# A change to a kernel

A Trainium2 kernel in raw Bass. Each change is traced through the code before it is run; then its result is given, and at the end why.

## The inputs

From the reference program:

~~~python
kernel_name = 'mk_gnn_preln_d2_gnn_r8_6cdd21'
~~~

The reference program's inputs, by name, type and shape:

~~~text
x: float32 [6250, 128]
src: int32 [206250]
dst: int32 [206250]
L0_gnn_W1: float32 [128, 128]
L0_gnn_b1: float32 [128]
L0_gnn_W2: float32 [128, 128]
L0_gnn_b2: float32 [128]
L0_gnn_ln1_g: float32 [128]
L0_gnn_ln1_b: float32 [128]
L0_gnn_ln2_g: float32 [128]
L0_gnn_ln2_b: float32 [128]
L0_gnn_ei_w1: float32 [256, 64]
L0_gnn_ei_b1: float32 [64]
L0_gnn_ei_w2: float32 [64, 64]
L0_gnn_ei_b2: float32 [64]
L0_gnn_eu_w1: float32 [320, 128]
L0_gnn_eu_b1: float32 [128]
L0_gnn_eu_w2: float32 [128, 64]
L0_gnn_eu_b2: float32 [64]
L0_gnn_lne_g: float32 [64]
L0_gnn_lne_b: float32 [64]
L0_gnn_ew_w: float32 [64, 1]
L0_gnn_ew_b: float32 [1]
L1_gnn_W: float32 [256, 128]
L1_gnn_b: float32 [128]
~~~

## The kernel

This version passes the check below. Parts that the changes do not touch are left out, as marked.

~~~python
import concourse.bass as bass
from concourse import mybir
from contextlib import ExitStack
F32 = mybir.dt.float32
I32 = mybir.dt.int32
BF16 = mybir.dt.bfloat16
F16 = mybir.dt.float16
ALU = mybir.AluOpType
ACT = mybir.ActivationFunctionType
AXX = mybir.AxisListType.X
ds = bass.ds
SP = mybir.EngineType.SP
DVE = mybir.EngineType.DVE
POOL = mybir.EngineType.Pool
def build(nc, x, src, dst, W1, b1, W2, b2, ln1_g, ln1_b, ln2_g, ln2_b, ei_w1, ei_b1, ei_w2, ei_b2,
          eu_w1, eu_b1, eu_w2, eu_b2, lne_g, lne_b, ew_w, ew_b, L1_W, L1_b, out):
    P = 128
    N, D = x.shape
    E = src.shape[0]
    NT = -(-N // P)
    NPAD = NT * P
    FULL = N // NT
    REST = N - FULL * NT
    SUB = 4
    GE = SUB * P
    U = 4
# ... lines 27 to 30 left out
    WIN = 32
    MAXR = N // WIN + 1
    NALL = NPAD + WIN
# ... lines 34 to 37 left out
    CW = 11
# ... lines 39 to 43 left out
    CELLS = NT * CW
    CN = CG * CW
    QG = G * GE // CGE
    assert SUB * SW == P and STEPS % 2 == 1 and SUB * HT <= 512
# ... lines 48 to 53 stand in the diff
    LN_EPS = 1e-5
    def done(i):
        return i + 1 + CREDIT
    ctx = ExitStack()
    with ctx:
        sb = lambda n, s, d=F32: ctx.enter_context(nc.sbuf_tensor(n, s, d))
        sem = lambda n: ctx.enter_context(nc.semaphore(n))
        dram = lambda n, s, d=F32: nc.dram_tensor(n, s, d, kind="Internal").ap()
        rel_d = dram("rel_d", (EPAD,))
        span_d = dram("span_d", (G,), I32)
        base_d = dram("base_d", (G,), I32)
        deg_d = dram("deg_d", (2, NPAD))
        srcp_d = dram("srcp_d", (EPAD,), BF16)
        kept_d = dram("kept_d", (G, P, SUB * D))
        cbase_d = dram("cbase_d", (QG,), I32)
        cspan_d = dram("cspan_d", (QG,), I32)
# ... lines 70 to 78 stand in the diff
        area = counts_sb[:, NT * D:2 * NT * D]
        counts = counts_sb[:, :].bitcast(BF16).rearrange("p (b t n) -> p b t n", b=2, t=NT)
        big = area[:, :].rearrange("p (t d) -> p t d", d=D)
        rows_first = counts_sb[:, 0:2 * U * SUB * (ED + D)].rearrange("p (s u j f) -> p s u j f", s=2, u=U, j=SUB)
        rows_again = counts_sb[:, 0:2 * U * SUB * (PR + D)].rearrange("p (s u j f) -> p s u j f", s=2, u=U, j=SUB)
        assert 2 * U * SUB * (ED + D) <= NT * D and 2 * U * SUB * (PR + D) <= 2 * NT * D and WE <= P
# ... lines 85 to 101 left out
        pieces = sb("pieces", [P, 3 * NT * D // 2 + 2 * 2 * (P + CELLS + 1) // 2])
# ... lines 103 to 108 left out
        o6 = GE
# ... lines 110 to 115 left out
        parts = pieces[:, o6:o6 + 2 * U * D].rearrange("p (s f) -> p s f", s=2)
        o6 += 2 * U * D
        folded = pieces[:, o6:o6 + 2 * U * SW].rearrange("p (s w) -> p s w", s=2)
        o6 += 2 * U * SW
        junk = pieces[:, o6:o6 + U * SUB * HT].rearrange("p (j t) -> p j t", j=U * SUB)
        o6 += U * SUB * HT
# ... lines 122 to 128 stand in the diff
        s_off = sb("s_off", [P, 1])
        wd = sb("wd", [P, U * SUB])
        wr = sb("wr", [P, U * SUB])
        acc = sb("acc", [P, NALL])
        rel = sb("rel", [P, K])
        ew = sb("ew", [P, K])
        rawz = sb("rawz", [P, K])
        tmpb = sb("tmpb", [P, K])
        idx = sb("idx", [P, 2, U * SUB], I32)
        o_idx = 3 * NT * D // 2 - K
        idx_all = pieces[:, o_idx:o_idx + K].bitcast(I32)
# ... lines 140 to 146 stand in the diff
        zw16 = sb("zw16", [P, U * SUB])
        zl16 = sb("zl16", [P, U * SUB])
# ... lines 149 to 151 left out
        tT = pieces[:, o5:o5 + U * GE].rearrange("p (u e) -> p u e", u=U)
        o5 += U * GE
        te = pieces[:, o9:o9 + 2 * SUB * ED].rearrange("p (s j f) -> p s j f", s=2, j=SUB)
# ... lines 155 to 161 stand in the diff
        staged_sums = sb("staged_sums", [P, 2, CN])
        iota_row0 = sb("iota_row0", [P, WIN])
        iota_row = sb("iota_row", [P, WIN])
        iota_i = sb("iota_i", [P, WIN], I32)
# ... lines 166 to 171 stand in the diff
        s1 = sb("s1", [P, NT])
        s2 = sb("s2", [P, NT])
# ... lines 174 to 203 left out
        pb = lambda n: ctx.enter_context(nc.psum_tensor(n, [P, 512], F32))
        pt = [pb("pt0"), pb("pt1")]
        pu = [pb("pu0"), pb("pu1")]
        pz = [pb("pz0"), pb("pz1")]
        pd = [pb("pd0"), pb("pd1")]
        s_load = sem("loaded")
        s_store = sem("stored")
# ... lines 211 to 216 left out
        s_win = [[sem(f"window_in{s}_{u}") for u in range(U)] for s in range(2)]
        s_hotT = sem("hotT_ready")
        s_hot = sem("hot_ready")
        s_t = sem("t_done")
# ... lines 221 to 248 left out
        s_consts = sem("constants_made")
# ... lines 250 to 261 left out
        s_tab = sem("table_tiles_ready")
# ... lines 263 to 273 left out
        s_split = sem("third_piece_made")
        s_code = sem("codes_made")
        s_upper = sem("upper_half_marked")
        s_stats2 = sem("x_statistics")
        s_var2 = sem("x_variance")
# ... lines 279 to 291 stand in the diff
            nc.gpsimd.sem_clear(range(all_sems[0].num, all_sems[0].num + len(all_sems)))
            nc.all_engine_barrier()
        def chain(eng, sm):
            n = [0]
            def link(ins):
                n[0] += 1
                ins.then_inc(sm, 1)
                eng.wait_ge(sm, n[0])
# ... lines 300 to 305 left out
        TB = GE // P
        CHUNKS = [(c * TB, min(TB, NT - c * TB)) for c in range(-(-NT // TB))]
        NC = len(CHUNKS)
        PIECES = [(0, 3 * TB), (3 * TB, 6 * TB), (6 * TB, 9 * TB), (9 * TB, NT)]
        piece_of = lambda t: min(t // (3 * TB), 3)
        LAST_OF = [3, 6, 9, NC]
# ... lines 312 to 317 left out
        ROUND = 1.5 * 2.0 ** 23
# ... lines 319 to 343 left out
        zeros = stage[0:WIN, :, :].rearrange("p s d -> p (s d)")
# ... lines 345 to 358 left out
        with nc.Block() as block:
            @block.gpsimd
            def _(pool):
# ... lines 362 to 371 left out
                nc.gpsimd.iota(iota_i[:, :], pattern=[[1, WIN]], base=0, channel_multiplier=0).then_inc(s_pool, 1)
                nc.gpsimd.iota(iota_c[:, :], pattern=[[0, 1]], base=-ED, channel_multiplier=1).then_inc(s_pool, 1)
                nc.gpsimd.iota(cells_i, pattern=[[1, CELLS + 1]], base=1, channel_multiplier=0).then_inc(s_pool, 1)
                nc.gpsimd.iota(parts_i, pattern=[[1, P]], base=0, channel_multiplier=0).then_inc(s_pool, 1)
                nc.gpsimd.iota(sw_i, pattern=[[1, SW], [0, U * SUB]], base=0, channel_multiplier=0).then_inc(s_pool, 1)
# ... lines 377 to 382 stand in the diff
                def rows_in(rows_i, given, s_):
                    m = GP // 16 * 16
# ... lines 385 to 390 left out
                for k, (a, b) in enumerate(PIECES):
                    x_parts(sp, x, a, b, s_x[k], True)
# ... lines 393 to 400 stand in the diff
                sp.dma_start(rel_d.rearrange("(p e) -> p e", p=GP), gdst).then_inc(s_store, 16)
                sp.wait_ge(s_relq, 6 + QS)
                sp.dma_start(cbase_d.rearrange("(p q) -> p q", p=GP), cint[:, 0:QS]).then_inc(s_store, 16)
# ... lines 404 to 407 left out
                rows_of = lambda d_: d_.rearrange("(p t) f -> p t f", t=NT)
                for k, (a, b) in enumerate(PIECES):
                    sp.wait_ge(s_norm, LAST_OF[k])
# ... lines 411 to 422 stand in the diff
                    act.dma_start(d_, s_).then_inc(s_weights, 16)
                load(w_pq[:, 0:ED], ei_w1[0:D, :])
# ... lines 425 to 437 left out
                def root(k):
                    a, b = PIECES[k]
                    act.wait_ge(s_var, 4 * k + 4)
                    nc.scalar.activation(var[:, a:b], var[:, a:b], ACT.Sqrt, bias=eps_ln[:, 0:1]).then_inc(s_sqrt, 1)
                def normalize(c):
                    a, n = CHUNKS[c]
                    act.wait_ge(s_scaled, 2 * piece_of(a) + 2)
                    for t in range(a, a + n):
                        last = nc.scalar.activation(h_sb[:, t, :], x_sb[:, t, :], ACT.Relu,
                                                    bias=shift0[:, t:t + 1], scale=rstd[:, t:t + 1])
                    last.then_inc(s_norm, 1)
                def fetch(c):
# ... lines 450 to 453 left out
                    nc.scalar.activation(turned[:, c % 2, 0:n * P], pt[c % 2][:, 0:n * P], ACT.Copy).then_inc(s_turned, 1)
# ... lines 455 to 479 left out
            def _(pe):
# ... lines 481 to 488 left out
                def project(c):
                    a, n = CHUNKS[c]
                    pe.wait_ge(s_turned, c + 1)
                    if c >= 2:
                        pe.wait_ge(s_tab, c - 1)
# ... lines 494 to 517 left out
                nc.tensor.transpose(pd[0][0:ED, 256:256 + P], wv[:, 0:ED], ident[:, :]).then_inc(s_t, 1)
# ... lines 519 to 527 left out
                mm(pd[1][:, 140:142], ones[:, :], prod[:, :]).then_inc(s_t, 1)
            @block.vector
            def _(dve):
# ... lines 531 to 538 left out
                nc.vector.tensor_copy(sw_ids.rearrange("p w c -> p (w c)"), sw_i).then_inc(s_consts, 1)
                nc.vector.tensor_scalar(neg_p[0:HP, :], iota_c[0:HP, :], float(ED), -1.0, ALU.add, ALU.mult)
                nc.vector.tensor_scalar(neg_p[HP:P, :], iota_c[HP:P, :], float(ED - HP), -1.0, ALU.add, ALU.mult)
# ... lines 542 to 547 stand in the diff
                v = gdst.rearrange("p (u e) -> p u e", u=U)
                rel_link(nc.vector.tensor_reduce(gmin, v, axis=AXX, op=ALU.min))
                rel_link(nc.vector.tensor_reduce(gmax, v, axis=AXX, op=ALU.max))
                for u in range(U):
                    rel_link(nc.vector.tensor_scalar(v[:, u, :], v[:, u, :], gmin[:, u:u + 1], None, ALU.subtract))
                rel_link(nc.vector.tensor_tensor(gmax, gmax, gmin, ALU.subtract))
# ... lines 554 to 578 left out
                def biased(c):
                    a, n = CHUNKS[c]
                    dve.wait_ge(s_proj, c + 1)
                    nc.vector.tensor_tensor(big[:, a:a + n, :], pu[c % 2][:, 0:n * P].rearrange("p (t f) -> p t f", f=P),
                                            pq_bias[:, :].unsqueeze(1).broadcast_to([P, n, P]), ALU.add).then_inc(s_tab, 1)
# ... lines 584 to 588 left out
                dve.wait_ge(s_consts, 1)
# ... lines 590 to 630 left out
                nc.vector.tensor_tensor(lvec[:, 3:4], lvec[:, 0:1], lvec[:, 2:3], ALU.mult).then_inc(s_dve, 1)
# ... lines 632 to 637 left out
                dve.wait_ge(s_t, 1)
# ... lines 639 to 641 left out
                dve.wait_ge(s_t, 2)
# ... lines 643 to 666 left out
        def reset_windows(clear_weights=False, clear_rows=0):
            with nc.Block() as block:
# ... lines 669 to 671 left out
                    sp.wait_ge(s_load, 16)
                @block.vector
# ... lines 674 to 679 stand in the diff
                    if clear_rows:
                        nc.vector.memset(acc[0:clear_rows, 0:NPAD], 0.0)
            end_stage()
# ... lines 683 to 688 stand in the diff
            sp.dma_start(kept_d[ds(it * U + u, 1), :, :].rearrange("o p (j d) -> (o p) j d", d=D),
                         rows[:, par, u, :, keep:keep + D]).then_inc(s_keep[par][u], 16)
        def gather_rows(pool, rows, table, width, free):
            def step(it, par, k, first):
# ... lines 693 to 696 left out
                nc.gpsimd.tensor_copy(idx[:, par, :], idx_all[:, ds(it * U * SUB, U * SUB)]).then_inc(s_idx, 1)
# ... lines 698 to 716 left out
        def bases_of(eng, it):
            return nc.values_load_multi_w_load_instructions(
                base_sb[0:1, ds(it * U, U)], engines=(eng,), min_val=0, max_val=NALL - WIN)[1]
# ... lines 720 to 727 stand in the diff
                def _(sp):
                    def windows_of(it, par, k, u, firsts):
# ... lines 730 to 738 stand in the diff
                            windows_of(it, par, 0, u, firsts)
                    def step(it, par, k):
                        firsts = bases_of(SP, it + 1)
                        for u in range(U):
                            keep_rows(sp, rows, it - 1, 1 - par, k - 1 + par, u, width)
                            sp.wait_ge(used, done((it - 1) * U + u))
                            windows_of(it + 1, 1 - par, k + par, u, firsts)
                    first_windows(0, 0)
                    first_windows(1, 1)
# ... lines 748 to 754 stand in the diff
                    step(STEPS - 2, 1, STEPS // 2 - 1)
                    for u in range(U):
                        keep_rows(sp, rows, STEPS - 2, 1, STEPS // 2 - 1, u, width)
# ... lines 758 to 764 stand in the diff
                @block.gpsimd
                def _(pool):
                    gather_rows(pool, rows, gtab, width + D, used)
                @block.vector
# ... lines 769 to 778 stand in the diff
                        if update:
                            dve.wait_ge(s_z, done(i))
                            z = pz[u % 2][:, 0:SUB * (ED + 1)].rearrange("p (j f) -> p j f", f=ED + 1)
# ... lines 782 to 784 left out
                        else:
# ... lines 786 to 788 left out
                            nc.vector.tensor_tensor(te[:, u % 2, :, :], rows[:, par, u, :, 0:ED], q, ALU.add
                                                    ).then_inc(s_t, 1)
                            dve.wait_ge(s_t, done(i))
                            nc.vector.scalar_tensor_tensor(te[:, u % 2, :, :].rearrange("p j f -> p (j f)"),
                                                           te[:, u % 2, :, :].rearrange("p j f -> p (j f)"), 0.0,
                                                           wl4[:, :, :].rearrange("p j f -> p (j f)"),
                                                           ALU.max, ALU.mult).then_inc(s_relu, 1)
# ... lines 796 to 799 left out
                    def link(it, k, ins):
                        ins.then_inc(s_dve, 1)
                        dve.wait_ge(s_dve, it * LINKS + k)
# ... lines 803 to 819 left out
                    def hot_of(it):
                        dve.wait_ge(s_sum, done(it * U - 1))
                        nc.vector.tensor_tensor(
                            hot[:, :, :], iota_row[:, :].unsqueeze(2).broadcast_to([P, WIN, U * SUB]),
                            rel[:, ds(it * U * SUB, U * SUB)].unsqueeze(1).broadcast_to([P, WIN, U * SUB]),
                            ALU.is_equal).then_inc(s_hot, 1)
# ... lines 826 to 836 left out
                    def step(it, par, k, behind, last):
                        if behind > 1:
                            keep_weights(it - 2)
                            firsts = bases_of(DVE, it - 2)
                        for u in range(U):
# ... lines 842 to 851 left out
                            if behind > 0 and update and u == 1:
                                scale(it - 1)
                        if update:
                            variance(it)
                    for s_ in (s_zcp, s_hot, s_kept, s_acc) + ((s_hotT,) if update else (s_t, s_relu)):
                        dve.sem_inc(s_, CREDIT)
# ... lines 858 to 864 stand in the diff
                    step(1, 1, 0, 1, False)
                    with dve.Fori(0, (STEPS - 3) // 2) as q:
# ... lines 867 to 869 left out
                    if update:
                        scale(STEPS - 1)
                    for it in (STEPS - 2, STEPS - 1):
                        keep_weights(it)
                        firsts = bases_of(DVE, it)
# ... lines 875 to 879 left out
                def _(pe):
                    def t_of(it, par, k, u):
# ... lines 882 to 890 left out
                        for j in range(SUB):
                            nc.tensor.matmul(pu[u % 2][:, j * P:(j + 1) * P], rows[:, par, u, j, ED:PR],
                                             ident[:, :], start=(j == 0), stop=False, is_transpose=True,
# ... lines 894 to 905 stand in the diff
                        pe.wait_ge(s_urelu if update else s_relu, done(i))
                        pe.wait_ge(s_zcp, done(i - 2))
                        for j in range(SUB):
                            if update:
                                o = pz[u % 2][:, j * (ED + 1):(j + 1) * (ED + 1)]
                                nc.tensor.matmul(o, tT[0:WE, u, j * P:(j + 1) * P], wz[0:WE, :], start=True, stop=False)
# ... lines 912 to 927 left out
                    def q_of(it, par, k, u):
                        i = it * U + u
                        pe.wait_ge(s_hotT, done(i))
                        pe.wait_ge(s_zcp, done(i - 2))
# ... lines 932 to 939 stand in the diff
                            if not update:
                                q_of(it, par, k, u)
# ... lines 942 to 968 left out
                def _(act):
                    for s_ in (s_sig,) + ((s_relu, s_urelu) if update else (s_hotT, s_sq)):
# ... lines 971 to 984 stand in the diff
                        nc.scalar.activation(v16[:, :], v16[:, :], ACT.Sqrt, bias=eps_ln[:, 0:1]).then_inc(s_sqrt, 1)
                    def weights_of(it):
                        if update:
# ... lines 988 to 992 left out
                        nc.scalar.activation(wts[:, :, :, 0], zl16[:, :].rearrange("p (u j) -> p u j", u=U),
                                             ACT.Sigmoid, bias=(zb if update else ewl)[:, 0:1],
                                             scale=-1.0 if update else 1.0).then_inc(s_sig, 1)
                    def relus(it, u):
                        i = it * U + u
                        act.wait_ge(s_t, done(i))
# ... lines 999 to 1002 left out
                        nc.scalar.activation(uT[:, u % 2, :], pu[u % 2][:, :], ACT.Relu,
                                             bias=eub1[:, 0:1]).then_inc(s_urelu, 1)
# ... lines 1005 to 1041 left out
        def sum_kept_round(x_again=False):
# ... lines 1043 to 1058 left out
            with nc.Block() as block:
                @block.sync
                def _(sp):
                    def load(it, par):
                        for q in range(PAIRS):
                            sp.wait_ge(s_sq, done(it * PAIRS + q - 2 * PAIRS))
                            for h in range(2):
                                sp.dma_start(srcp_row[h * HP:(h + 1) * HP, par * PAIRS + q, :],
                                             srcp_d[ds((it * U + 2 * q + h) * GE, GE)].rearrange("(o e) -> o e", o=1)
                                             .broadcast_to([HP, GE])).then_inc(s_win[par][q], 16)
# ... lines 1069 to 1084 left out
                def _(act):
# ... lines 1086 to 1088 left out
                    def one_hots(it, par, k):
                        for q in range(PAIRS):
                            n = it * PAIRS + q
                            slot = par * PAIRS + q
                            act.wait_ge(s_win[par][q], 32 * (k + 1))
                            act.wait_ge(s_oh, done(n - 1))
                            nc.scalar.activation(dist, srcp_row[:, slot, :], ACT.Square,
                                                 bias=neg_p[:, 0:1]).then_inc(s_sq, 1)
                            act.wait_ge(s_sq, done(n))
                            act.wait_ge(s_look, looked_to(2 * (n - 2 * PAIRS) + 1))
                            nc.scalar.activation(hotp[:, slot, :], dist, ACT.Relu,
                                                 bias=1.0, scale=-1.0).then_inc(s_oh, 1)
# ... lines 1101 to 1167 left out
                def _(dve):
# ... lines 1169 to 1172 left out
                    def window_hits(it):
                        dve.wait_ge(s_hot, done(it - 1))
                        nc.vector.tensor_tensor(win_hit, sw_ids,
                                                rel_h[:, ds(it * NS, NS)].unsqueeze(1).broadcast_to([P, SW, NS]),
                                                ALU.is_equal).then_inc(s_hit, 1)
# ... lines 1178 to 1187 left out
                    def weigh(it):
                        dve.wait_ge(s_pick, done(it * U + U - 1))
                        nc.vector.tensor_tensor(wr[:, :], wd[:, :], ew[:, ds(it * NS, NS)], ALU.mult).then_inc(s_w, 1)
                    def hot_of(it, par):
# ... lines 1192 to 1194 left out
                        nc.vector.tensor_tensor(hotw[:, par, :, :], win_hit,
                                                wr[:, :].unsqueeze(1).broadcast_to([P, SW, NS]),
                                                ALU.mult).then_inc(s_hot, 1)
# ... lines 1198 to 1205 left out
                def _(pool):
# ... lines 1207 to 1209 left out
                    def step(it, par, k, before, left):
                        pool.wait_ge(s_staged, done(it))
                        firsts = bases_of(POOL, it)
# ... lines 1213 to 1226 left out
        def count_round():
# ... lines 1228 to 1230 left out
            with nc.Block() as block:
# ... lines 1232 to 1286 left out
                def _(act):
# ... lines 1288 to 1297 left out
                    def stage_sums(b, par):
                        act.wait_ge(s_prod, done(b))
                        act.wait_ge(s_acc, done((b - 2) * CG + CG - 1 + CG))
                        nc.scalar.activation(staged_sums[:, par, :], pz[par][:, 0:CN], ACT.Copy).then_inc(s_staged, 1)
# ... lines 1302 to 1315 left out
                def _(pool):
                    pool.sem_inc(s_acc, CREDIT + CG)
                    def batch(b, par):
                        pool.wait_ge(s_staged, done(b))
                        for g0 in range(0, CG, U):
                            n = min(U, CG - g0)
                            firsts = nc.values_load_multi_w_load_instructions(
# ... lines 1323 to 1356 left out
        def variance(dve, sm, h, lanes, mean_, gap_, var_):
# ... lines 1358 to 1360 left out
            nc.vector.tensor_tensor(gap_[:, a:b], me, mo, ALU.subtract).then_inc(sm, 1)
            dve.wait_ge(sm, 5 * h + 2)
            nc.vector.scalar_tensor_tensor(gap_[:, a:b], gap_[:, a:b], 0.25, gap_[:, a:b],
                                           ALU.mult, ALU.mult).then_inc(sm, 1)
            nc.vector.tensor_tensor(var_[:, a:b], ve, vo, ALU.add).then_inc(sm, 1)
            dve.wait_ge(sm, 5 * h + 4)
            nc.vector.scalar_tensor_tensor(var_[:, a:b], var_[:, a:b], 1.0 / D, gap_[:, a:b],
                                           ALU.mult, ALU.add).then_inc(sm, 1)
        def row_scales(dve, s_root, sm, h, mean_, var_, rstd_, shift_):
# ... lines 1370 to 1373 left out
            nc.vector.scalar_tensor_tensor(shift_[:, a:b], mean_[:, a:b], -0.5, rstd_[:, a:b],
                                           ALU.mult, ALU.mult).then_inc(sm, 1)
# ... lines 1376 to 1397 left out
        def copy_turned(act, c, turned_):
# ... lines 1399 to 1402 left out
            nc.scalar.activation(turned_[:, c % 2, 0:n * P], pu[c % 2][:, 0:n * P], ACT.Copy).then_inc(s_turned, 1)
# ... lines 1404 to 1420 left out
        def finish_first():
            both = counts_sb[:, 0:2 * NT * D].rearrange("p (t f) -> p t f", f=2 * D)
            staged_, turned_, _, lanes, (mean_, gap_, var_, rstd_, shift_, *_) = room(pieces)
            banks = [pz, pd]
            with nc.Block() as block:
# ... lines 1426 to 1430 left out
                def _(pe):
                    def project(c):
                        n = CHUNKS[c][1]
                        pe.wait_ge(s_turned, c + 1)
                        if c >= 2:
                            pe.wait_ge(s_tab, c - 1)
# ... lines 1437 to 1453 left out
                def _(dve):
                    def affine(c):
# ... lines 1456 to 1458 left out
                        nc.vector.tensor_tensor(v, v, bc_rows(2, n), ALU.mult).then_inc(s_aff, 1)
                        dve.wait_ge(s_aff, 2 * c + 1)
                        nc.vector.tensor_tensor(v, v, bc_rows(3, n), ALU.add).then_inc(s_aff, 1)
                    def take(c):
# ... lines 1463 to 1465 left out
                        nc.vector.tensor_copy(both[:, a:a + m, :], banks[c % 2][0][:, 0:m * 2 * D].rearrange(
                            "p (t f) -> p t f", f=2 * D)).then_inc(s_tab, 1)
# ... lines 1468 to 1491 left out
                def _(act):
                    def root(h):
                        a, b = HALVES[h]
                        act.wait_ge(s_var, 5 * h + 5)
                        nc.scalar.activation(var_[:, a:b], var_[:, a:b], ACT.Sqrt, bias=eps_ln[:, 0:1]).then_inc(s_sqrt, 1)
                    def normalize(c):
                        a, n = CHUNKS[c]
                        act.wait_ge(s_scaled, 2 if c < HALF else 4)
                        for t in range(a, a + n):
                            last = nc.scalar.activation(h_sb[:, t, :], h_sb[:, t, :], ACT.Identity,
                                                        bias=shift_[:, t:t + 1], scale=rstd_[:, t:t + 1])
# ... lines 1503 to 1528 left out
                def _(sp):
                    rows_of = lambda d_: d_.rearrange("(p t) f -> p t f", t=NT)
                    for k, (a, b) in enumerate(PIECES):
                        sp.wait_ge(s_aff, 2 * LAST_OF[k])
                        sp.dma_start(rows_of(tab_pr)[:, a:b, PR:PR + D], h_sb[:, a:b, :]).then_inc(s_store, 16)
# ... lines 1534 to 1540 stand in the diff
            staged_, turned_, rest_, lanes, (mean_, gap_, var_, rstd_, shift_, *_) = room(area)
            code = tmpb
            with nc.Block() as block:
                @block.gpsimd
                def _(pool):
# ... lines 1546 to 1548 left out
                    def rest_of(c):
                        a, n = CHUNKS[c]
                        pool.wait_ge(s_cast, c + 1)
                        if c >= 2:
                            pool.wait_ge(s_split, c - 1)
                        nc.gpsimd.tensor_tensor(tiles(rest_[:, c % 2, :], n), h_sb[:, a:a + n, :], h3[:, 0, a:a + n, :],
                                                ALU.subtract).then_inc(s_rest, 1)
                    def codes():
                        link = chain(pool, s_code)
                        pool.wait_ge(s_upper, 2)
# ... lines 1559 to 1573 left out
                def _(pe):
                    def project(c):
                        n = CHUNKS[c][1]
                        pe.wait_ge(s_turned, c + 1)
                        if c >= 2:
                            pe.wait_ge(s_tab, c - 1)
# ... lines 1580 to 1593 left out
                def _(dve):
                    def affine(c):
# ... lines 1596 to 1598 left out
                        nc.vector.tensor_tensor(v, v, bc_rows(4, n), ALU.mult).then_inc(s_aff, 1)
# ... lines 1600 to 1603 left out
                    def split(c):
                        a, n = CHUNKS[c]
                        dve.wait_ge(s_cast2, c + 1)
                        dve.wait_ge(s_upper, 2)
                        nc.vector.tensor_tensor(h3[:, 2, a:a + n, :], tiles(rest_[:, c % 2, :], n), h3[:, 1, a:a + n, :],
                                                ALU.subtract).then_inc(s_split, 1)
                    def own_part(c):
# ... lines 1611 to 1613 left out
                        nc.vector.tensor_tensor(h_sb[:, a:a + n, :], tiles(pz[c % 2], n), bc_rows(6, n),
                                                ALU.add).then_inc(s_tab, 1)
                    nc.vector.tensor_tensor(ew[:, :], idx_all, srct[:, :], ALU.subtract).then_inc(s_upper, 1)
                    nc.vector.tensor_scalar(code[:, :], srct[:, :], float(NT), None, ALU.is_ge).then_inc(s_upper, 1)
# ... lines 1618 to 1633 left out
                    dve.wait_ge(s_stats2, HALF)
# ... lines 1635 to 1643 left out
                    dve.wait_ge(s_stats2, NC)
# ... lines 1645 to 1653 left out
                def _(act):
                    def root(sm, done_, h):
                        a, b = HALVES[h]
                        act.wait_ge(sm, 5 * h + 5)
                        nc.scalar.activation(var_[:, a:b], var_[:, a:b], ACT.Sqrt, bias=eps_ln[:, 0:1]).then_inc(done_, 1)
                    def normalize(c):
                        a, n = CHUNKS[c]
                        act.wait_ge(s_scaled, 2 if c < HALF else 4)
                        for t in range(a, a + n):
                            last = nc.scalar.activation(h_sb[:, t, :], h_sb[:, t, :], ACT.Identity,
                                                        bias=shift_[:, t:t + 1], scale=rstd_[:, t:t + 1])
                        last.then_inc(s_norm, 1)
                    def rows_of_last(c):
                        a, n = CHUNKS[c]
                        act.wait_ge(s_scaled2, 2 if c < HALF else 4)
                        for t in range(a, a + n):
                            last = nc.scalar.activation(h_sb[:, t, :], x_sb[:, t, :], ACT.Relu,
                                                        bias=shift_[:, t:t + 1], scale=rstd_[:, t:t + 1])
                        last.then_inc(s_norm2, 1)
                        act.wait_ge(s_norm2, c + 1)
                        nc.scalar.activation(h3[:, 0, a:a + n, :], h_sb[:, a:a + n, :], ACT.Copy).then_inc(s_cast, 1)
                    def second_piece(c):
                        a, n = CHUNKS[c]
                        act.wait_ge(s_rest, c + 1)
                        act.wait_ge(s_upper, 1)
# ... lines 1679 to 1707 left out
                def _(sp):
                    sp.dma_start(rel[:, :], cell_d).then_inc(s_load, 16)
                    sp.dma_start(base_sb[:, :], cbase_d.rearrange("(o g) -> o g", o=1)).then_inc(s_load, 16)
                    for k, (a, b) in enumerate(PIECES):
                        sp.wait_ge(s_aff, 2 * LAST_OF[k])
                        sp.dma_start(x_d.rearrange("(p t) d -> p t d", t=NT)[:, a:b, :], x_sb[:, a:b, :]).then_inc(s_store, 16)
                    sp.wait_ge(s_store, 16 * len(PIECES))
                    sp.wait_ge(s_load, 32)
            end_stage()
        def finish_last():
            staged_ = room(pieces)[0]
            norms, scales_ = s1, s2
            with nc.Block() as block:
# ... lines 1721 to 1729 left out
                def _(dve):
# ... lines 1731 to 1748 left out
                    def add_x(c):
# ... lines 1750 to 1752 left out
                        nc.vector.tensor_tensor(x_sb[:, a:a + n, :], x_sb[:, a:a + n, :], big[:, a:a + n, :],
                                                ALU.add).then_inc(s_tab, 1)
# ... lines 1755 to 1767 left out
                def _(act):
                    act.preload_act_table(ACT.Sqrt)
                    def square(c):
                        a, n = CHUNKS[c]
                        act.wait_ge(s_aggs, c + 1)
                        nc.scalar.activation(h_sb[:, a:a + n, :], big[:, a:a + n, :], ACT.Square).then_inc(s_sq, 1)
# ... lines 1774 to 1800 left out
        def transpose_project(source, weight=None, width=D, into=None, add=False, to_acc=False):
            TB = GE // P
# ... lines 1803 to 1961 left out
~~~

## The check

Each version is built for the chip and then run in the instruction-level simulator with its race detector on. The run must end, and the outputs must be finite and agree with the reference within bounds. A version can fail by a data race, a semaphore race, a deadlock, NaN or inf, wrong values, a read of memory that it has not written, or a refusal by the build. The simulator fills memory that was never written with NaN and refuses most reads of bytes that still belong to an earlier tile. The race detector takes semaphore waits and drains, with what follows from them, as order. Queue order serves between TensorE's matmuls and transposes, except in the row-tile case below; on another engine it does not order a compute instruction's write after an earlier compute instruction's read, whatever the distance. It also counts as data races, when nothing orders them, two engines on one PSUM bank and 32-partition quadrant, reads included; two matmuls from different row tiles of one tiling mode into one bank and quadrant; and two Pool instructions in which different Q7 cores both read or both write the same 16 partitions, the cores being counted from each operand's start partition. A wait on an engine's compute instruction covers its earlier compute instructions. Most reads of SBUF or PSUM bytes last written under another tensor's name are refused, padding included.

## Change 1, to the kernel above

~~~diff
--- before.py
+++ after.py
@@ -48,6 +48,7 @@
     assert CB * CG <= QG and CB % 2 == 1 and CG % 2 == 0 and CGE <= 256
     ED = ei_w2.shape[0]
     WE = ED + WIN
+    TRI = 3 * WIN
     PR = ED + D
     K = G * SUB
     CREDIT = 4
@@ -70,9 +71,9 @@
         cell_d = dram("cell_d", (P, K))
         x_d = dram("x_d", (NPAD, D))
         tab_p = dram("tab_p", (NPAD, ED + D))
-        tab_q = dram("tab_q", (NALL, ED))
+        tab_q = dram("tab_q", (NALL, 3, ED), BF16)
         tab_pr = dram("tab_pr", (NPAD, PR + D))
-        tab_qs = dram("tab_qs", (NALL, PR))
+        tab_s = dram("tab_s", (NALL, D))
         counts_sb = sb("counts", [P, NT * CN])
         x_sb = counts_sb[:, 0:NT * D].rearrange("p (t d) -> p t d", d=D)
         h_sb = sb("h_sb", [P, NT, D])
@@ -122,7 +123,7 @@
         o5 = 0
         rel_rows = pieces[:, o5:o5 + 2 * U * GE].rearrange("p (s u e) -> p s u e", s=2, u=U)
         o5 += 2 * U * GE
-        rel_row = rel_rows[ED:WE, :, :, :]
+        rel_row = rel_rows[0:TRI, :, :, :]
         srct = sb("srct", [P, K])
         iota_t = sb("iota_t", [P, HT])
         neg_p = sb("neg_p", [P, 1])
@@ -140,7 +141,8 @@
         o9 = 3 * NT * D // 2
         hot = pieces[:, o9:o9 + U * SUB * WIN].rearrange("p (w c) -> p w c", w=WIN)
         o9 += U * SUB * WIN
-        win = tmpb[:, 0:2 * U * PR].rearrange("p (s u f) -> p s u f", s=2, u=U)
+        win = tmpb[:, 0:2 * U * D].rearrange("p (s u f) -> p s u f", s=2, u=U)
+        win3 = tmpb[0:TRI, 2 * U * D:2 * U * D + U * ED].bitcast(BF16).rearrange("p (s u f) -> p s u f", s=2, u=U)
         wu = sb("wu", [ED, D])
         wts = sb("wts", [P, U, SUB, 2])
         st16 = sb("st16", [P, U * SUB, 6])
@@ -155,7 +157,10 @@
         o9 += 2 * SUB * ED
         uT = pieces[:, o5:o5 + 2 * GE].rearrange("p (s e) -> p s e", s=2)
         o5 += 2 * GE
-        assert o5 <= o_idx and o6 <= o_idx and o9 <= 3 * NT * D // 2 + 2 * P + 2 * (CELLS + 1) and 2 * U * PR <= K
+        hot3 = pieces[0:TRI, o5:o5 + GE].bitcast(BF16).rearrange("p (s e) -> p s e", s=2)
+        o5 += GE
+        hotT3 = tT[0:TRI, :, 0:GE // 2].bitcast(BF16)
+        assert o5 <= o_idx and o6 <= o_idx and o9 <= 3 * NT * D // 2 + 2 * P + 2 * (CELLS + 1) and 2 * U * D + U * ED <= K
         base_sb = sb("base_sb", [1, QG], I32)
         cell_ids = sb("cell_ids", [P, CELLS + 1], F16)
         part_ids = sb("part_ids", [P, P], BF16)
@@ -166,6 +171,10 @@
         iota_c = sb("iota_c", [P, 1], I32)
         iota_col0 = sb("iota_col0", [P, 1])
         iota_col = sb("iota_col", [P, 1])
+        iota_third0 = sb("iota_third0", [P, 1])
+        iota_third = sb("iota_third", [P, 1])
+        q_parts = sb("q_parts", [P, 2, SUB, 3, ED], BF16)
+        q_rest = sb("q_rest", [P, 2, SUB, ED])
         ident = sb("ident", [P, P])
         neg_top = sb("neg_top", [1, 1])
         rounds_sb = sb("rounds_sb", [1, 6], I32)
@@ -279,13 +288,16 @@
         s_sqrt2 = sem("x_roots")
         s_scaled2 = sem("x_scales")
         s_norm2 = sem("x_normalized")
+        s_part = sem("q_part_made")
+        s_parted = sem("q_parts_stored")
         all_sems = [s_load, s_store, s_pool, s_dve, s_act, s_pe, s_idx, *sum(s_gat, []), *sum(s_win, []), s_hotT, s_hot, s_t,
                     s_relu, s_u, s_urelu, s_z, s_zcp, s_sum, s_acc, s_stage, s_sig, s_sqrt, s_kept,
                     *sum(s_keep, []), s_sq, s_oh, s_look, s_pick, s_w, s_hit, s_built, s_count, s_prod, s_staged, s_fold, s_pads, s_dsts, s_srcs, *s_x,
                     s_weights, s_consts, s_bias, s_rel, s_relq, s_srcq, s_span, s_stats, s_var, s_scaled, s_norm, s_turn,
                     s_turned, s_proj, s_tab, s_col, s_cols,
                     s_aggr, s_aggs, s_gelu, s_aff, s_tab2, s_xb, s_cast, s_cast2, s_rest,
-                    s_split, s_code, s_upper, s_stats2, s_var2, s_sqrt2, s_scaled2, s_norm2]
+                    s_split, s_code, s_upper, s_stats2, s_var2, s_sqrt2, s_scaled2, s_norm2,
+                    s_part, s_parted]
         assert sorted(s.num for s in all_sems) == list(range(all_sems[0].num, all_sems[0].num + len(all_sems)))
         def end_stage():
             nc.gpsimd.dma_reset()
@@ -377,6 +389,23 @@
                 pool.wait_ge(s_pool, 7)
                 nc.gpsimd.affine_select(out=ident[:, :], in_=ident[:, :], compare_op=ALU.not_equal, fill=1.0,
                                         base=0, pattern=[[-1, P]], channel_multiplier=1).then_inc(s_pool, 1)
+                def three_parts(c):
+                    a, n = CHUNKS[c]
+                    q = big[:, a:a + n, ED:2 * ED]
+                    rest = q_rest[:, c % 2, 0:n, :]
+                    to = [q_parts[:, c % 2, 0:n, k, :] for k in range(3)]
+                    pool.wait_ge(s_tab, c + 1)
+                    if c >= 2:
+                        pool.wait_ge(s_parted, 16 * (c - 1))
+                    nc.gpsimd.tensor_copy(to[0], q).then_inc(s_part, 1)
+                    pool.wait_ge(s_part, 4 * c + 1)
+                    nc.gpsimd.tensor_tensor(rest, q, to[0], ALU.subtract).then_inc(s_part, 1)
+                    pool.wait_ge(s_part, 4 * c + 2)
+                    nc.gpsimd.tensor_copy(to[1], rest).then_inc(s_part, 1)
+                    pool.wait_ge(s_part, 4 * c + 3)
+                    nc.gpsimd.tensor_tensor(to[2], rest, to[1], ALU.subtract).then_inc(s_part, 1)
+                for c in range(NC):
+                    three_parts(c)
             @block.sync
             def _(sp):
                 sp.wait_ge(s_pads, 3)
@@ -393,8 +422,9 @@
                     if k == 0:
                         rows_in(gsrc_i, src, s_srcs)
                 sp.wait_ge(s_pads, 4)
-                sp.dma_start(tab_q[NPAD:NALL, :], zeros[:, 0:ED]).then_inc(s_store, 16)
-                sp.dma_start(tab_qs[NPAD:NALL, :], zeros[:, 0:PR]).then_inc(s_store, 16)
+                sp.dma_start(tab_q[NPAD:NALL, :, :], zeros[:, 0:3 * ED // 2].bitcast(BF16).rearrange("p (k f) -> p k f", k=3)
+                             ).then_inc(s_store, 16)
+                sp.dma_start(tab_s[NPAD:NALL, :], zeros[:, 0:D]).then_inc(s_store, 16)
                 sp.wait_ge(s_rel, 6 + U)
                 sp.dma_start(base_d.rearrange("(p u) -> p u", p=GP), gint[:, 0:U]).then_inc(s_store, 16)
                 sp.dma_start(span_d.rearrange("(p u) -> p u", p=GP), gint[:, U:2 * U]).then_inc(s_span, 16)
@@ -411,12 +441,17 @@
                     sp.dma_start(rows_of(tab_p)[:, a:b, ED:ED + D], h_sb[:, a:b, :]).then_inc(s_store, 16)
                     sp.wait_ge(s_tab, LAST_OF[k])
                     sp.dma_start(rows_of(tab_p)[:, a:b, 0:ED], big[:, a:b, 0:ED]).then_inc(s_store, 16)
-                    sp.dma_start(rows_of(tab_q[0:NPAD, :])[:, a:b, :], big[:, a:b, ED:2 * ED]).then_inc(s_store, 16)
+                    for c in range(0 if k == 0 else LAST_OF[k - 1], LAST_OF[k]):
+                        c0, n = CHUNKS[c]
+                        sp.wait_ge(s_part, 4 * c + 4)
+                        sp.dma_start(tab_q[0:NPAD, :, :].rearrange("(p t) k f -> p t k f", t=NT)[:, c0:c0 + n, :, :],
+                                     q_parts[:, c % 2, 0:n, :, :]).then_inc(s_parted, 16)
                 sp.wait_ge(s_srcq, 7)
                 sp.dma_start(srcp_d.rearrange("(p e) -> p e", p=GP), gsrcp).then_inc(s_store, 16)
                 sp.wait_ge(s_cols, 4 * NF)
                 sp.dma_start(cell_d, cell_cols[:, :]).then_inc(s_store, 16)
-                sp.wait_ge(s_store, 16 * (4 + 1 + 12 + 2))
+                sp.wait_ge(s_parted, 16 * NC)
+                sp.wait_ge(s_store, 16 * (4 + 1 + 8 + 2))
             @block.scalar
             def _(act):
                 def load(d_, s_):
@@ -542,6 +577,10 @@
                 nc.vector.tensor_reduce(fold, ident[:, :].rearrange("p (j w) -> p w j", w=SW), axis=AXX, op=ALU.add)
                 nc.vector.tensor_copy(iota_row0[:, :], iota_i[:, :])
                 nc.vector.tensor_copy(iota_col0[:, :], iota_c[:, :])
+                nc.vector.tensor_scalar(iota_third0[:, :], iota_c[:, :], float(ED - 1), 1.0 / 3.0, ALU.add, ALU.mult
+                                        ).then_inc(s_consts, 1)
+                dve.wait_ge(s_consts, 2)
+                nc.vector.tensor_scalar(iota_third0[:, :], iota_third0[:, :], ROUND, ROUND, ALU.add, ALU.subtract)
                 rel_link = chain(dve, s_rel)
                 dve.wait_ge(s_dsts, 48)
                 rel_link(nc.vector.tensor_copy(gdst, gdst_i))
@@ -674,6 +713,7 @@
                 def _(dve):
                     nc.vector.tensor_copy(iota_row[:, :], iota_row0[:, :])
                     nc.vector.tensor_copy(iota_col[:, :], iota_col0[:, :])
+                    nc.vector.tensor_copy(iota_third[:, :], iota_third0[:, :])
                     nc.vector.memset(s_off[:, :], 0.0)
                     if clear_weights:
                         nc.vector.memset(ew[:, :], 0.0)
@@ -683,6 +723,7 @@
         def next_windows(dve, link):
             link(nc.vector.tensor_scalar(iota_row[:, :], iota_row[:, :], float(WIN), None, ALU.add))
             link(nc.vector.tensor_scalar(iota_col[:, :], iota_col[:, :], float(WIN), None, ALU.add))
+            link(nc.vector.tensor_scalar(iota_third[:, :], iota_third[:, :], float(WIN), None, ALU.add))
             link(nc.vector.tensor_scalar(base_sb[:, 0:G], base_sb[:, 0:G], WIN, NPAD, ALU.add, ALU.min))
         def keep_rows(sp, rows, it, par, k, u, keep):
             sp.wait_ge(s_gat[par][u], 16 * SUB * (k + 1))
@@ -720,8 +761,9 @@
         def edge_round(update):
             width = PR if update else ED
             rows = rows_again if update else rows_first
-            gtab, wtab = (tab_pr, tab_qs) if update else (tab_p, tab_q)
+            gtab = tab_pr if update else tab_p
             used = s_u if update else s_t
+            LOADED = 48 if update else 32
             LINKS = 8
             with nc.Block() as block:
                 @block.sync
@@ -730,9 +772,11 @@
                         i = it * U + u
                         sp.dma_start(rel_row[:, par, u, :],
                                      rel_d[ds(i * GE, GE)].rearrange("(o e) -> o e", o=1)
-                                     .broadcast_to([WIN, GE])).then_inc(s_win[par][u], 16)
-                        sp.dma_start(win[ED:WE, par, u, 0:width], wtab[ds(firsts[u], WIN), :]
+                                     .broadcast_to([TRI, GE])).then_inc(s_win[par][u], 16)
+                        sp.dma_start(win3[:, par, u, :], tab_q[ds(firsts[u], WIN), :, :].rearrange("w k f -> (w k) f")
                                      ).then_inc(s_win[par][u], 16)
+                        if update:
+                            sp.dma_start(win[ED:WE, par, u, :], tab_s[ds(firsts[u], WIN), :]).then_inc(s_win[par][u], 16)
                     def first_windows(it, par):
                         firsts = bases_of(SP, it)
                         for u in range(U):
@@ -748,7 +792,6 @@
                     if not update:
                         rows_of = lambda d_: d_.rearrange("(p t) f -> p t f", t=NT)
                         sp.dma_start(rows_of(tab_pr)[:, :, 0:ED], big[:, :, 0:ED]).then_inc(s_store, 16)
-                        sp.dma_start(rows_of(tab_qs[0:NPAD, :])[:, :, 0:ED], big[:, :, ED:2 * ED]).then_inc(s_store, 16)
                     with sp.Fori(0, (STEPS - 3) // 2) as q:
                         step(2 * q + 1, 1, q)
                         step(2 * q + 2, 0, q + 1)
@@ -758,7 +801,7 @@
                     for u in range(U):
                         keep_rows(sp, rows, STEPS - 1, 0, STEPS // 2, u, width)
                     if not update:
-                        sp.wait_ge(s_store, 32)
+                        sp.wait_ge(s_store, 16)
                     for u in range(U):
                         sp.wait_ge(s_keep[0][u], 16 * (STEPS // 2 + 1))
                         sp.wait_ge(s_keep[1][u], 16 * (STEPS // 2))
@@ -769,10 +812,13 @@
                 def _(dve):
                     def hotT_of(it, par, k, u):
                         i = it * U + u
-                        dve.wait_ge(s_win[par][u], 32 * (k + 1))
+                        dve.wait_ge(s_win[par][u], LOADED * (k + 1))
+                        dve.wait_ge(s_t, done(i - 2))
+                        nc.vector.tensor_scalar(hot3[:, u % 2, :], rel_row[:, par, u, :],
+                                                iota_third[0:TRI, 0:1], None, ALU.is_equal)
                         dve.wait_ge(s_z, done(i - U))
                         nc.vector.tensor_scalar(
-                            tT[ED:WE, u, :], rel_row[:, par, u, :],
+                            tT[ED:WE, u, :], rel_rows[ED:WE, par, u, :],
                             iota_col[ED:WE, 0:1], None, ALU.is_equal).then_inc(s_hotT, 1)
                     def take_z(it, par, u):
                         i = it * U + u
@@ -858,7 +904,7 @@
                     if update:
                         for s in range(2):
                             for u in range(U):
-                                nc.vector.tensor_copy(win[0:ED, s, u, ED:PR], wu[:, :])
+                                nc.vector.tensor_copy(win[0:ED, s, u, :], wu[:, :])
                         hotT_of(0, 0, 0, 0)
                         hotT_of(0, 0, 0, 1)
                     step(0, 0, 0, 0, False)
@@ -894,12 +940,12 @@
                                              skip_group_check=True)
                         pe.wait_ge(s_hotT, done(i))
                         pe.nop(nofuse=True)
-                        nc.tensor.matmul(pt[u % 2][0:ED, :], win[ED:WE, par, u, 0:ED], tT[ED:WE, u, :],
+                        nc.tensor.matmul(pt[u % 2][0:ED, :], win3[:, par, u, :], hot3[:, u % 2, :],
                                          start=False, stop=True, skip_group_check=True).then_inc(s_t, 1)
                     def u_of(it, par, u):
                         i = it * U + u
                         pe.wait_ge(s_relu, done(i))
-                        nc.tensor.matmul(pu[u % 2][:, :], win[0:WE, par, u, ED:PR], tT[0:WE, u, :],
+                        nc.tensor.matmul(pu[u % 2][:, :], win[0:WE, par, u, :], tT[0:WE, u, :],
                                          start=False, stop=True, skip_group_check=True).then_inc(s_u, 1)
                     def z_of(it, u):
                         i = it * U + u
@@ -932,8 +978,8 @@
                         pe.wait_ge(s_gat[par][u], 16 * SUB * (k + 1))
                         pe.nop(nofuse=True)
                         for j in range(SUB):
-                            last = nc.tensor.matmul(pz[u % 2][:, j * ED:(j + 1) * ED], tT[ED:WE, u, j * P:(j + 1) * P],
-                                                    win[ED:WE, par, u, 0:ED], start=True, stop=True)
+                            last = nc.tensor.matmul(pz[u % 2][:, j * ED:(j + 1) * ED], hotT3[:, u, j * P:(j + 1) * P],
+                                                    win3[:, par, u, :], start=True, stop=True)
                         last.then_inc(s_z, 1)
                     def step(it, par, k, first, last):
                         for u in range(U):
@@ -971,14 +1017,14 @@
                         act.sem_inc(s_, CREDIT)
                     def hotT_by_distance(it, par, k, u):
                         i = it * U + u
-                        apart = uT[ED:WE, u % 2, :]
-                        act.wait_ge(s_win[par][u], 32 * (k + 1))
+                        apart = uT[0:TRI, u % 2, :]
+                        act.wait_ge(s_win[par][u], LOADED * (k + 1))
                         act.wait_ge(s_hotT, done(i - 2))
-                        nc.scalar.activation(apart, rel_row[:, par, u, :], ACT.Square, bias=iota_col[ED:WE, 0:1],
+                        nc.scalar.activation(apart, rel_row[:, par, u, :], ACT.Square, bias=iota_third[0:TRI, 0:1],
                                              scale=-1.0).then_inc(s_sq, 1)
                         act.wait_ge(s_sq, done(i))
                         act.wait_ge(s_z, done(i - U))
-                        nc.scalar.activation(tT[ED:WE, u, :], apart, ACT.Relu,
+                        nc.scalar.activation(hotT3[:, u, :], apart, ACT.Relu,
                                              bias=1.0, scale=-1.0).then_inc(s_hotT, 1)
                     def root_of(it):
                         act.wait_ge(s_dve, it * LINKS + 4)
@@ -1534,7 +1580,7 @@
                         sp.wait_ge(s_tab, LAST_OF[k])
                         sp.wait_ge(s_tab2, min(LAST_OF[k], NC - 1))
                         sp.dma_start(rows_of(tab_pr)[:, a:b, ED:PR], both[:, a:b, 0:D]).then_inc(s_store, 16)
-                        sp.dma_start(rows_of(tab_qs[0:NPAD, :])[:, a:b, ED:PR], both[:, a:b, D:2 * D]).then_inc(s_store, 16)
+                        sp.dma_start(rows_of(tab_s[0:NPAD, :])[:, a:b, :], both[:, a:b, D:2 * D]).then_inc(s_store, 16)
                     sp.wait_ge(s_store, 16 * 3 * len(PIECES))
             end_stage()
         def finish_second():
~~~

### Trace

1. Hunks in order.
- Names: `TRI = 3*WIN` = 96. `tab_q` becomes bf16 (NALL, 3, ED); `tab_qs` becomes `tab_s` (NALL, D).
- `rel_row` moves to partitions 0:96. `win` narrows to D columns; `win3` takes `U*ED` words of `tmpb`; `hot3` takes GE words of `pieces`; `hotT3` is a bf16 view of `tT`.
- New tensors: `iota_third0`, `iota_third`, `q_parts`, `q_rest`. New semaphores: `s_part`, `s_parted`, both in `all_sems`.
- Pool: `three_parts(c)` for every chunk.
- SP: padding rows, a store of `q_parts` per chunk on `s_parted`, new totals.
- DVE: third indices, one more link in `next_windows`, `hot3` in `hotT_of`.
- Edge round: 32 or 48 per window, new matmul operands, ACT one-hots on 96 rows, `tab_s` in `finish_first`.

2. Is the shape arithmetic right? `big[:, a:a+n, ED:2*ED]` inside a D-wide row, beside P-wide projections, fits D = 128 and ED = 64. `win3` has U\*ED = 256 fp32 words, which is 512 bf16 = 2\*4\*64. `hot3` has GE = 512 words, which is 2\*512 bf16. `hotT3[:, u, :]` has 256 words, which is 512 bf16. The assertion `2*U*D + U*ED <= K` asks 1280 where the old one asked 1536. Each view matches its matmul: `[96,64]` stationary with `[96,512]` moving, or `[96,128]` with `[96,64]`, both operands bf16.

3. Does partition p select window row p//3? The rearrangement `"w k f -> (w k) f"` puts part k of row w at 3w+k. `iota_c` is p-64; plus 63, times 1/3, gives (p-1)/3. For p = 0, 1, 2, 3 this is -1/3, 0, 1/3, 2/3, and adding and subtracting ROUND gives 0, 0, 0, 1; p = 95 gives 31.33, hence 31. The indices are correct. The in-place rounding follows `dve.wait_ge(s_consts, 2)`, its second increment, so the read is ordered. `reset_windows` copies it to `iota_third` in a later block.

4. Do the three parts carry the value? `to[0]` is bf16(q), `rest` is q minus it in fp32, `to[1]` is bf16(rest), and `to[2]` is the remainder. Within a chunk, waits on 4c+1, 4c+2 and 4c+3 follow each producer. Pool reads only SBUF here, which its ports allow; `big` is ready by `pool.wait_ge(s_tab, c + 1)`.

5. Can `q_parts` be overwritten while a store still reads it? It has two slots, `c % 2`. Chunk 2 reuses slot 0 after `pool.wait_ge(s_parted, 16 * (c - 1))`, that is 16. The store of chunk c waits `s_part >= 4c+4` and increments the single semaphore `s_parted` by 16.
 - Chunk 0 has no reuse wait; after its four operations `s_part` reaches 4.
 - Chunk 1 has none either; `s_part` reaches 8 with no need for store 0 to have finished.
 - SP first passes `sp.wait_ge(s_tab, LAST_OF[k])` with value 3, then issues store 0 once `s_part` is 4 and store 1 once it is 8. No wait on `s_parted` stands between them.
 - Both may therefore be in flight while Pool waits for 16.

6. Does one queue order the two stores? The Trainium skill's DMA page says no: completion is not FIFO per issuing engine, and each DMA's 16 is made of increments from engines finishing independently. When two DMAs in flight share a semaphore, a wait meant for the earlier can be met by increments of the later, and the page asks for one semaphore per in-flight slot. For example, 10 increments of store 0 and 6 of store 1 make 16. Pool then executes `tensor_copy(to[0], q)` into slot 0 while store 0 may still read it.

7. Does any other wait force store 0 before store 1? Store 1 waits only for `s_part >= 8`, and Pool's chunk 1 waits only for `s_tab >= 2` and its own `s_part` values. Nothing consults store 0. In a middle trip, c = 5 waits 64 for stores 0 to 3. Store 4 needs `s_part >= 20`, reached by chunk 4, which Pool finishes before this wait; so store 4 may add to the count while store 3 is unfinished. The last trip c = NC-1 is the same. The final `sp.wait_ge(s_parted, 16 * NC)` is a total and safe, but comes too late. The ambiguity of the intermediate waits is real.

8. Is there a deadlock before this? Store 0 needs `s_tab >= 3`, which DVE's `biased` supplies from the projections; the printed lines show no wait in `biased` on Pool's parts or on these stores. Pool at c = 2 then gets its 16. No cycle is visible.

9. Totals: each piece still makes two `s_store` stores, 4\*2 = 8, so 4+1+8+2 fits the removed third store. The first edge round lost the `tab_qs` copy, and its wait drops from 32 to 16. `finish_first` keeps three per piece.

10. Edge round windows: `LOADED` is 32 for two DMAs and 48 for three, on a separate semaphore per `[par][u]`, and SP refills after `used`. `hot3` slot u%2 waits `s_t` of i-2, the matmul that read it. The increment on the following `tT` write covers the earlier `hot3` write. `hotT3` keeps the `s_z` wait of i-U. `rel_rows[ED:WE]` lies inside the loaded 0:96.

11. The full SBUF total and the `o5 <= o_idx` bound rest on omitted lines; `q_parts` and `q_rest` add 3072 + 2048 bytes per partition. The use of the extra `next_windows` link is omitted too. None of these decides the verdict.

12. The firmest finding is the reuse wait on `s_parted`: from chunk 2 on, increments of two unordered stores can meet it. That is present on the schedule SP naturally follows, issuing stores 0 and 1 nearly together, and it comes in the first block. The overwrite of `q_parts` is its consequence, so a semaphore race is expected to be reported first, with a data race the next likeliest.

Verdict before the run: it fails with a semaphore race (chance of passing: 10 in 100).

### Result

The version failed with a semaphore race.

~~~text
SemaphoreRace: Pool (I-89) waits for semaphore $198 q_parts_stored >= 16, which can be met by SP (I-236) (incremented it to 16) and also by SP (I-238) (incremented it to 32): on hardware the wait may pass after either.
~~~

## Why change 1 failed

Another version passed the same check. Against the failing version:

~~~diff
--- before.py
+++ after.py
@@ -289,7 +289,7 @@
         s_scaled2 = sem("x_scales")
         s_norm2 = sem("x_normalized")
         s_part = sem("q_part_made")
-        s_parted = sem("q_parts_stored")
+        s_parted = [sem(f"q_parts_stored{k}") for k in range(2)]
         all_sems = [s_load, s_store, s_pool, s_dve, s_act, s_pe, s_idx, *sum(s_gat, []), *sum(s_win, []), s_hotT, s_hot, s_t,
                     s_relu, s_u, s_urelu, s_z, s_zcp, s_sum, s_acc, s_stage, s_sig, s_sqrt, s_kept,
                     *sum(s_keep, []), s_sq, s_oh, s_look, s_pick, s_w, s_hit, s_built, s_count, s_prod, s_staged, s_fold, s_pads, s_dsts, s_srcs, *s_x,
@@ -297,7 +297,7 @@
                     s_turned, s_proj, s_tab, s_col, s_cols,
                     s_aggr, s_aggs, s_gelu, s_aff, s_tab2, s_xb, s_cast, s_cast2, s_rest,
                     s_split, s_code, s_upper, s_stats2, s_var2, s_sqrt2, s_scaled2, s_norm2,
-                    s_part, s_parted]
+                    s_part, *s_parted]
         assert sorted(s.num for s in all_sems) == list(range(all_sems[0].num, all_sems[0].num + len(all_sems)))
         def end_stage():
             nc.gpsimd.dma_reset()
@@ -396,7 +396,7 @@
                     to = [q_parts[:, c % 2, 0:n, k, :] for k in range(3)]
                     pool.wait_ge(s_tab, c + 1)
                     if c >= 2:
-                        pool.wait_ge(s_parted, 16 * (c - 1))
+                        pool.wait_ge(s_parted[c % 2], 16 * (c // 2))
                     nc.gpsimd.tensor_copy(to[0], q).then_inc(s_part, 1)
                     pool.wait_ge(s_part, 4 * c + 1)
                     nc.gpsimd.tensor_tensor(rest, q, to[0], ALU.subtract).then_inc(s_part, 1)
@@ -445,12 +445,13 @@
                         c0, n = CHUNKS[c]
                         sp.wait_ge(s_part, 4 * c + 4)
                         sp.dma_start(tab_q[0:NPAD, :, :].rearrange("(p t) k f -> p t k f", t=NT)[:, c0:c0 + n, :, :],
-                                     q_parts[:, c % 2, 0:n, :, :]).then_inc(s_parted, 16)
+                                     q_parts[:, c % 2, 0:n, :, :]).then_inc(s_parted[c % 2], 16)
                 sp.wait_ge(s_srcq, 7)
                 sp.dma_start(srcp_d.rearrange("(p e) -> p e", p=GP), gsrcp).then_inc(s_store, 16)
                 sp.wait_ge(s_cols, 4 * NF)
                 sp.dma_start(cell_d, cell_cols[:, :]).then_inc(s_store, 16)
-                sp.wait_ge(s_parted, 16 * NC)
+                sp.wait_ge(s_parted[0], 16 * ((NC + 1) // 2))
+                sp.wait_ge(s_parted[1], 16 * (NC // 2))
                 sp.wait_ge(s_store, 16 * (4 + 1 + 8 + 2))
             @block.scalar
             def _(act):
~~~

Each `q_parts` store does `.then_inc(s_parted, 16)` on one semaphore, while Pool guards slot reuse with `pool.wait_ge(s_parted, 16 * (c - 1))`.

At c = 2 the threshold is 16. Pool has already finished chunks 0 and 1, so `s_part` is 8. SP, past `sp.wait_ge(s_tab, LAST_OF[k])`, can issue store 0 at 4 and store 1 at 8 with no completion wait between. Store 1 can then supply part of the 16 meant for store 0. The message names I-236 reaching 16 and I-238 reaching 32; these are likely stores 0 and 1.

The deciding rule is in the message and on the DMA page: completion is not FIFO per issuing engine, and a semaphore shared by two DMAs in flight can reach a threshold early. Pool could overwrite slot 0 while store 0 still reads it, so a chip would be harmed: wrong rows in `tab_q` (not run).

The repair cures it. With `s_parted[c % 2]` and `16 * (c // 2)`, c = 2 waits for 16 on semaphore 0, where only store 0 can have counted. Store 2 needs `s_part` at 12, reached after that wait. At c = 4 the threshold is 32, from stores 0 and 2. The final waits split into `(NC + 1) // 2` and `NC // 2`.

The trace in hindsight. The forecast was right. Steps 5 to 7 decided it: `s_part` values of 4 and 8 let both stores go out, and 16 can be made from a mixture such as 10 + 6. The middle trip also recounts: c = 5 waits for 64, and store 4 needs 20. Step 2 infers D = 128 and ED = 64. Step 3's count on `s_consts` and step 11 rest partly on left-out lines. The passing version keeps the third indices, the bf16 parts and the `LOADED` counts, so the doubts of steps 3, 4, 8, 9 and 10 are settled for the check.

To carry over. When a change adds a double buffer drained by DMA stores, check whether the reuse wait can be met by the other slot's store; give each in-flight slot its own semaphore and count per slot.
